# A change to a kernel

A Trainium2 kernel in Tile for eight cores. Each change is traced through the code before it is run; then its result is given, and at the end why.

## The inputs

From the reference program:

~~~python
kernel_name = 'mk_decoder_postln_d1_seqx_r2_db4401'
~~~

The reference program's inputs, by name, type and shape, before any split over the cores:

~~~text
x: bfloat16 [16, 256, 512]
ctx_1024: bfloat16 [16, 256, 512]
L0_attn_ln_gamma: bfloat16 [512]
L0_attn_ln_beta: bfloat16 [512]
L0_attn_Wq: bfloat16 [512, 512]
L0_attn_bq: bfloat16 [512]
L0_attn_Wk: bfloat16 [512, 512]
L0_attn_bk: bfloat16 [512]
L0_attn_Wv: bfloat16 [512, 512]
L0_attn_bv: bfloat16 [512]
L0_attn_Wo: bfloat16 [512, 512]
L0_attn_bo: bfloat16 [512]
L0_xattn_Wq: bfloat16 [512, 1024]
L0_xattn_Wk: bfloat16 [512, 1024]
L0_xattn_Wv: bfloat16 [512, 1024]
L0_xattn_Wo: bfloat16 [1024, 512]
L0_ffn_Wr: bfloat16 [512, 8]
L0_ffn_W1: bfloat16 [8, 512, 2048]
L0_ffn_b1: bfloat16 [8, 2048]
L0_ffn_W2: bfloat16 [8, 2048, 512]
L0_ffn_b2: bfloat16 [8, 512]
~~~

## The kernel

This version passes the check below.

~~~python
import math
import numpy as np
import concourse.bass as bass
import concourse.tile as tile
from concourse import mybir
from concourse.libnrt import CoreAddress, logical_to_physical_core_id
from concourse.replica_groups import get_dma_mask_from_physical
BF = mybir.dt.bfloat16
F32 = mybir.dt.float32
U32 = mybir.dt.uint32
ALU = mybir.AluOpType
ACT = mybir.ActivationFunctionType
P = 128
EPS = 1e-5
def input_shard_spec():
    ax = ("core_a", "core_b", "hbm")
    return {"x": (ax, None, None), "ctx_1024": (ax, None, None)}
def _tables():
    import ml_dtypes
    inv = 1.0 / 10000.0 ** (np.arange(0, 32, 2, dtype=np.float32) / 32.0)
    fr = np.arange(256, dtype=np.float32)[:, None] * inv[None, :].astype(np.float32)
    d = np.arange(P) % 32
    cos = np.cos(fr)[:, d // 2].T
    sin = np.sin(fr)[:, d // 2].T * np.where(d % 2 == 0, -1.0, 1.0)[:, None]
    ident = np.eye(P)
    perm = np.zeros((P, P))
    perm[np.arange(P), np.arange(P) ^ 1] = 1.0
    tab = np.concatenate([ident, perm, cos, cos, sin, sin], axis=1)
    return tab.astype(ml_dtypes.bfloat16)
class Sched:
    BANKS = 8
    def __init__(self):
        self.t = 0.0
        self.busy = {"act": 0.0, "dve": 0.0, "pool": 0.0}
        self.ev = {}
        self.free = []
        self.streams = []
    def pe(self, cost):
        self.t += cost
    def on(self, eng, cost, after=None):
        t = max(self.busy[eng], (self.t if after is None else after) + 0.12) + cost
        self.busy[eng] = t
        return t
    def done(self, t, n=1):
        self.free += [t] * n
    def add(self, gen, prio):
        self.streams.append([prio, gen, 0.0, 0])
        self.streams.sort(key=lambda q: q[0])
        self.step(next(q for q in self.streams if q[1] is gen))
    def step(self, st):
        r = next(st[1], "end")
        if isinstance(r, str):
            self.streams.remove(st)
        else:
            st[2], st[3] = r
    def ready(self, st):
        w = st[2]
        if not isinstance(w, (int, float)):
            w = self.ev.get(w, 1e9)
        if st[3] and len(self.free) >= self.BANKS:
            w = max(w, self.free[st[3] - self.BANKS - 1])
        return w
    def run(self, until=None):
        while self.streams and not (until is not None and until in self.ev):
            rs = [(self.ready(q), q) for q in self.streams]
            go = [q for r, q in rs if r <= self.t + 0.05]
            if not go:
                t = min(r for r, _ in rs)
                assert t < 1e8, [(q[2], q[3]) for q in self.streams]
                self.t = t
                continue
            self.step(go[0])
class Cached:
    def __init__(self, pool):
        self.pool, self.seen = pool, {}
    def tile(self, shape, dt, name):
        if name not in self.seen:
            self.seen[name] = self.pool.tile(shape, dt, name=name)
        return self.seen[name]
class Arena:
    def __init__(self, tiles):
        self.room, self.seen = [[t, 0] for t in tiles], {}
    def cut(self, n):
        for r in self.room:
            if r[1] + n <= 4096:
                r[1] += n
                return r[0][:, r[1] - n:r[1]]
        raise AssertionError(n)
    def tile(self, shape, dt, name, tag=None, bufs=1):
        m = int(np.prod(shape[1:]))
        n = m * (2 if dt == F32 else 1)
        bufs = {"e": 4, "xoT": 2, "aoT": 2}.get(tag, bufs)
        slots = self.seen.setdefault(tag or name, [])
        slots.append(self.cut(n + (-n) % 16) if len(slots) < bufs else slots.pop(0))
        v = slots[-1][0:shape[0], 0:n]
        v = v.bitcast(F32) if dt == F32 else v
        ax = "abcd"[:len(shape) - 1]
        return v.rearrange(f"p ({' '.join(ax)}) -> p {' '.join(ax)}", **dict(zip(ax, shape[1:]))) if len(shape) > 2 else v
class K:
    def __init__(self, tc, ins, outs):
        self.tc, self.nc, self.ins, self.out = tc, tc.nc, ins, outs[0]
        self.safe, self.ch = False, {}
    def run(self):
        tc, nc = self.tc, self.nc
        from contextlib import ExitStack
        with ExitStack() as st:
            self.c = Cached(st.enter_context(tc.sbuf_pool(name="keep", bufs=1)))
            self.wp = st.enter_context(tc.sbuf_pool(name="wts", bufs=8))
            self.wk = st.enter_context(tc.sbuf_pool(name="small", bufs=2))
            self.ps = st.enter_context(tc.psum_pool(name="ps", bufs=2))
            nc.scalar.preload_act_table_set("natural_log_exp_and_others")
            st.enter_context(tc.manual_schedule(engines={mybir.EngineType.PE, mybir.EngineType.Activation}))
            with tc.sbuf_pool(name="attn", bufs=1) as self.a:
                S = self.S = Sched()
                S.t = 3.2
                self.load()
                self.prep()
                self.ln1()
                S.add(self.ctx_k(), 5)
                S.add(self.front(), 0)
                S.add(self.chain_b(0), 1)
                S.add(self.chain_b(1), 2)
                S.add(self.ctx_v(), 3)
                S.run()
            self.f = st.enter_context(tc.sbuf_pool(name="ffn", bufs=1, reuse_waits="tile"))
            self.every = [[self.f.tile([P, 7, 512], BF, name=f"every{b}{t}") for t in range(2)] for b in range(2)]
            self.cc = st.enter_context(tc.collective(
                replica_groups=[list(range(8))],
                shared_outs=[self.every[b][t][:] for b in range(2) for t in range(2)], sems=4))
            cnt = nc.values_load(self.c.seen["ok"][0:1, 0:1], min_val=0, max_val=P)
            with tc.If(cnt < P, preferred_fallthrough_block=False) as bad:
                self.redo()
                self.rest()
            with bad.Else():
                self.rest()
    def rest(self):
        nc = self.nc
        nc.scalar.preload_act_table_set("gelu_and_others")
        S = self.S = Sched()
        self.ch.pop(1, None)
        S.add(self.tail_b1(), 2)
        S.add(self.ffn1(0), 3)
        S.run()
        S.add(self.ffn2(0), 0)
        S.run()
        S.add(self.ffn1(1), 0)
        for t in range(2):
            self.finish(0, t)
        S.run()
        nc.scalar.preload_act_table_set("natural_log_exp_and_others")
        S.add(self.ffn2(1), 0)
        S.run()
    def tail_b1(self):
        for t in range(2):
            self.tq[1, t] = self.tq[1, t][0], 1.5 + t
        yield from self.ln(1, "x2", self.x2T[1])
        yield from self.route(1)
    def redo(self):
        tiles = [t for e in self.ch[0] for w in e for t in w]
        tiles = [t.rearrange("p k f -> p (k f)") for t in tiles]
        tiles += [self.f.tile([P, 4096], BF, name="w2", tag="w2", bufs=6)[:] for _ in range(6)]
        tiles += [self.f.tile([P, 16, 256], BF, name="hT", tag="hT", bufs=4)[:].rearrange("p k f -> p (k f)") for _ in range(4)]
        self.a, self.safe, self.S = Arena(tiles), True, Sched()
        self.load()
        self.prep()
        self.ln1()
        for g in (self.ctx_k(), self.front(), self.ctx_v(), self.chain_b(0), self.chain_b(1)):
            for _ in g:
                pass
        self.safe = False
    def wtile(self):
        if self.safe:
            return self.a.tile([P, 4096], BF, name="w", tag="w", bufs=4)
        return self.wp.tile([P, 4096], BF, name="w", tag="w")
    def load(self):
        nc, c, A, ins = self.nc, self.c, self.a, self.ins
        self.ctx = A.tile([P, 4, 512], BF, name="ctx", tag="cx")
        self.x = A.tile([P, 4, 512], BF, name="x")
        if not self.safe:
            self.tab = nc.inline_tensor(_tables(), "rope_tab")
        tab = self.tab
        self.pm = c.tile([P, 256], BF, name="pm")
        self.cs = A.tile([P, 1024], BF, name="cs")
        nc.scalar.dma_start(out=self.pm[:], in_=tab[:, 0:256])
        self.ident = self.pm[:, 0:128]
        self.perm = self.pm[:, 128:256]
        self.cos = self.cs[:, 0:512]
        self.sin = self.cs[:, 512:1024]
        for b in range(2):
            nc.sync.dma_start(out=self.ctx[:, 2 * b:2 * b + 2, :], in_=ins["ctx_1024"][b].rearrange("(t p) d -> p t d", p=P))
        self.xWk = [None, None]
        wt = self.wtile()
        wv = wt[:].rearrange("p (h k f) -> p h k f", h=2, k=4)
        for h in range(2):
            nc.sync.dma_start(out=wv[:, h], in_=ins["L0_xattn_Wk"][:, h * 512:(h + 1) * 512].rearrange("(k p) f -> p k f", p=P))
            self.xWk[h] = wv[:, h]
            if h == 0:
                for b in range(2):
                    nc.scalar.dma_start(out=self.x[:, 2 * b:2 * b + 2, :], in_=ins["x"][b].rearrange("(t p) d -> p t d", p=P))
        self.vec = A.tile([24, 128], BF, name="vec")
        for i, n in enumerate(["ln_gamma", "ln_beta", "bq", "bk", "bv"]):
            nc.gpsimd.dma_start(out=self.vec[4 * i:4 * i + 4, :], in_=ins["L0_attn_" + n].rearrange("(k p) -> k p", p=P))
        self.bo = A.tile([1, 512], BF, name="bo")
        def ld(eng, ap, k, name=None):
            t = self.wtile() if name is None else A.tile([P, 4096], BF, name=name)
            v = t[:].rearrange("p (k f) -> p k f", k=k)
            eng.dma_start(out=v, in_=ap.rearrange("(k p) f -> p k f", p=P))
            return v
        t1 = self.wtile()
        t2 = self.wtile()
        a = t1[:].rearrange("p (w k f) -> p w k f", w=2, k=4)
        b = t2[:].rearrange("p (w k f) -> p w k f", w=2, k=4)
        self.Wq, self.Wk, self.Wv = a[:, 0], a[:, 1], b[:, 0]
        self.Wo = b[:, 1]
        for dst, n in ((self.Wq, "Wq"), (self.Wk, "Wk"), (self.Wv, "Wv"), (self.Wo, "Wo")):
            nc.sync.dma_start(out=dst, in_=ins["L0_attn_" + n].rearrange("(k p) f -> p k f", p=P))
            if n == "Wq":
                nc.scalar.dma_start(out=self.cs[:], in_=tab[:, 256:1280])
        nc.gpsimd.dma_start(out=self.bo[:], in_=ins["L0_attn_bo"].rearrange("(o f) -> o f", o=1))
        self.xWv = ld(nc.sync, ins["L0_xattn_Wv"], 4)
        self.xWq = ld(nc.sync, ins["L0_xattn_Wq"], 4, "xWq")
        self.xWo = ld(nc.sync, ins["L0_xattn_Wo"], 8, "xWo")
        self.Wrb = A.tile([P, 4, 8], BF, name="Wrb")
        nc.sync.dma_start(out=self.Wrb[:], in_=ins["L0_ffn_Wr"].rearrange("(k p) e -> p k e", p=P))
        self.b1 = c.tile([8, 2048], BF, name="b1")
        nc.sync.dma_start(out=self.b1[:], in_=ins["L0_ffn_b1"][:, :])
        self.b2 = c.tile([8, 512], BF, name="b2")
        nc.sync.dma_start(out=self.b2[:], in_=ins["L0_ffn_b2"][:, :])
        self.rs, self.xs, self.rt, self.tq, self.xqT = ({} for _ in range(5))
        self.x1T = [A.tile([P, 4, 256], BF, name=f"x1T{b}") for b in range(2)]
        self.x2T = [c.tile([P, 4, 256], BF, name=f"x2T{b}") for b in range(2)]
        self.xr = [[c.tile([P, 512], F32, name=f"xr{b}{t}") for t in range(2)] for b in range(2)]
        self.rec = A.tile([P, 4, 32], F32, name="rec")
        rec = [self.rec[:, i, :].rearrange("p (t h) -> p t h", t=2) for i in range(4)]
        self.rec1, self.rec2 = rec[:2], rec[2:]
        self.eps = c.tile([P, 1], F32, name="eps")
        nc.vector.memset(self.eps[:], EPS)
        self.one_r = c.tile([1, P], F32, name="one_r")
        nc.vector.memset(self.one_r[:], 1.0)
        self.one_cb = c.tile([P, 1], BF, name="one_cb")
        nc.vector.memset(self.one_cb[:], 1.0)
        self.one_rb = c.tile([1, P], BF, name="one_rb")
        nc.vector.memset(self.one_rb[:], 1.0)
    def fix(self, name, shape, dt=F32):
        return self.c.tile(shape, dt, name=name)
    def ln_sums(self, src, mv=None):
        nc = self.nc
        st = self.wk.tile([P, 6], F32, name="st", tag="st", bufs=4)
        mv = self.wk.tile([P, 2], F32, name="mv", tag="mv", bufs=4) if mv is None else mv
        nc.vector.bn_stats(st[:], src)
        nc.vector.bn_aggr(mv[:], st[:])
        return mv
    def ln_rstd(self, mv, rs=None):
        nc = self.nc
        rs = self.wk.tile([P, 2], F32, name="rs", tag="rs", bufs=6) if rs is None else rs
        nc.scalar.activation(rs[:, 0:1], mv[:, 1:2], ACT.Ln, bias=self.eps[:])
        nc.scalar.activation(rs[:, 0:1], rs[:, 0:1], ACT.Exp, scale=-0.5)
        return rs
    def ln_rstd_dve(self, mv, rs=None):
        nc = self.nc
        rs = self.wk.tile([P, 2], F32, name="rs", tag="rs", bufs=6) if rs is None else rs
        w = self.wk.tile([P, 4], F32, name="nw", tag="nw", bufs=4)
        v, h, y = w[:, 0:1], w[:, 1:2], w[:, 2:3]
        I32 = mybir.dt.int32
        nc.vector.tensor_scalar(v, mv[:, 1:2], EPS, None, op0=ALU.add)
        nc.vector.tensor_scalar(w[:, 3:4].bitcast(I32), v.bitcast(I32), 1, None, op0=ALU.arith_shift_right)
        nc.vector.tensor_scalar(y.bitcast(I32), w[:, 3:4].bitcast(I32), -1, 0x5F3759DF, op0=ALU.mult, op1=ALU.add)
        nc.vector.tensor_scalar(h, v, -0.5, None, op0=ALU.mult)
        t = w[:, 3:4]
        for i in range(3):
            nc.vector.scalar_tensor_tensor(t, y, h, y, op0=ALU.mult, op1=ALU.mult)
            nc.vector.scalar_tensor_tensor(rs[:, 0:1] if i == 2 else y, t, 1.5, y, op0=ALU.add, op1=ALU.mult)
        return rs
    def ln_stats(self, src, dve=False):
        mv = self.ln_sums(src)
        return mv, self.ln_rstd_dve(mv) if dve else self.ln_rstd(mv)
    def mm(self, dt=F32, shape=None):
        return self.ps.tile(shape or [P, 512], dt, name="pb", tag="pb", bufs=8)
    def prep(self):
        nc, c, A = self.nc, self.c, self.a
        self.ctxT = A.tile([P, 4, 512], BF, name="ctxT")
        for t in range(4):
            pt = self.mm(BF, [P, 4, 128])
            for k in range(4):
                nc.tensor.transpose(pt[:, k, :], self.ctx[:, t, k * 128:(k + 1) * 128], self.ident)
            nc.scalar.copy(self.ctxT[:, :, t * 128:(t + 1) * 128], pt[:])
    def ln1(self):
        nc, c, A = self.nc, self.c, self.a
        xh = A.tile([P, 4, 512], BF, name="xh", tag="cx")
        for t in range(4):
            mv, rs = self.ln_stats(self.x[:, t, :])
            nc.vector.tensor_scalar(xh[:, t, :], self.x[:, t, :], mv[:, 0:1], rs[:, 0:1], op0=ALU.subtract, op1=ALU.mult)
        self.xh = xh
        self.Wr = c.tile([P, 4, 8], F32, name="Wr")
        nc.gpsimd.tensor_copy(self.Wr[:], self.Wrb[:])
    def front(self):
        nc, A, S = self.nc, self.a, self.S
        yield 12.5, 1
        xh = self.xh
        pv = self.mm(BF, [P, 20])
        nc.tensor.transpose(pv[:], self.vec[0:20, :], self.ident[0:20, 0:20])
        self.col = A.tile([P, 20], F32, name="col")
        nc.vector.tensor_copy(self.col[:], pv[:])
        self.bvc = A.tile([P, 4], BF, name="bvc")
        nc.vector.tensor_copy(self.bvc[:], pv[:, 16:20])
        S.pe(0.1)
        S.done(S.on("dve", 0.2))
        self.xnT = A.tile([P, 4, 512], BF, name="xnT")
        for k in range(4):
            yield 0, 1
            pt = self.mm(BF, [P, 512])
            for t in range(4):
                nc.tensor.transpose(pt[:, t * 128:(t + 1) * 128], xh[:, t, k * 128:(k + 1) * 128], self.ident)
            nc.vector.tensor_scalar(self.xnT[:, k, :], pt[:], self.col[:, k:k + 1], self.col[:, 4 + k:5 + k], op0=ALU.mult, op1=ALU.add)
            S.pe(0.27)
            tx = S.on("dve", 0.6)
            S.done(tx)
        self.qT = [A.tile([P, 512], BF, name=f"qT{m}") for m in range(4)]
        self.kT = [A.tile([P, 512], BF, name=f"kT{m}") for m in range(4)]
        pend = []
        def rope(qb, dst, name):
            p2 = self.mm()
            nc.tensor.matmul(p2[:], lhsT=self.perm, rhs=qb[:], start=True, stop=True)
            t1 = A.tile([P, 512], BF, name="t1", tag="t1", bufs=2)
            nc.gpsimd.tensor_tensor(t1[:], qb[:], self.cos, ALU.mult)
            t2 = A.tile([P, 512], BF, name="t2", tag="t2", bufs=2)
            nc.vector.tensor_tensor(t2[:], p2[:], self.sin, ALU.mult)
            nc.vector.tensor_tensor(dst[:], t1[:], t2[:], ALU.add)
            S.pe(0.26)
            S.done(S.on("dve", 0.6))
            S.ev[name] = S.on("dve", 0.4) + 0.15
        tm = tx
        for m in range(4):
            for W, dst, bc, name in ((self.Wq, self.qT[m], 8, ("q", m)), (self.Wk, self.kT[m], 12, ("k", m))):
                yield tm, 1
                p = self.mm()
                for k in range(4):
                    nc.tensor.matmul(p[:], lhsT=W[:, k, m * 128:(m + 1) * 128], rhs=self.xnT[:, k, :], start=(k == 0), stop=(k == 3))
                qb = A.tile([P, 512], BF, name="qb", tag="qb", bufs=3)
                nc.scalar.activation(qb[:], p[:], ACT.Identity, bias=self.col[:, bc + m:bc + m + 1])
                S.pe(1.05)
                tq = S.on("act", 0.48)
                S.done(tq)
                if pend:
                    yield pend[0][3], 1
                    rope(*pend.pop()[:3])
                pend.append((qb, dst, name, tq))
            if m == 0:
                yield from self.vproj()
        yield pend[0][3], 1
        rope(*pend.pop()[:3])
        yield from self.brow()
    def ctx_k(self):
        nc, A, S = self.nc, self.a, self.S
        self.xkT = [A.tile([P, 512], BF, name=f"xkT{m}") for m in range(8)]
        self.xv = [A.tile([P, 2, 16, 65], BF, name=f"xv{b}") for b in range(2)]
        for m in range(8):
            yield 6.3, 1
            p = self.mm()
            for k in range(4):
                nc.tensor.matmul(p[:], lhsT=self.xWk[m // 4][:, k, (m % 4) * 128:(m % 4 + 1) * 128], rhs=self.ctxT[:, k, :], start=(k == 0), stop=(k == 3))
            nc.scalar.copy(self.xkT[m][:], p[:])
            S.pe(1.2)
            S.done(S.on("act", 0.48))
        for b in range(2):
            nc.gpsimd.memset(self.xv[b][:, :, :, 64:65], 1.0)
        S.ev["xk"] = S.t + 0.7
    def ctx_v(self):
        nc, S = self.nc, self.S
        yield "xk", 1
        for t in range(4):
            for h in range(2):
                yield 19.5, 1
                p = self.mm()
                for k in range(4):
                    nc.tensor.matmul(p[:], lhsT=self.ctxT[:, k, t * 128:(t + 1) * 128], rhs=self.xWv[:, k, h * 512:(h + 1) * 512], start=(k == 0), stop=(k == 3))
                nc.vector.tensor_copy(self.xv[t // 2][:, t % 2, h * 8:(h + 1) * 8, 0:64], p[:].rearrange("p (h d) -> p h d", h=8))
                S.pe(1.05)
                tx = S.on("dve", 0.6)
                S.done(tx)
            if t % 2:
                S.ev["xv", t // 2] = tx
    def vproj(self):
        nc, A, S = self.nc, self.a, self.S
        self.v = [A.tile([P, 16, 33], BF, name=f"v{t}") for t in range(4)]
        for t in range(4):
            nc.gpsimd.memset(self.v[t][:, :, 32:33], 1.0)
        for t in range(4):
            yield 0, 1
            p = self.mm()
            for k in range(4):
                nc.tensor.matmul(p[:], lhsT=self.xnT[:, k, t * 128:(t + 1) * 128], rhs=self.Wv[:, k, :], start=(k == 0), stop=(k == 3))
            nc.scalar.copy(self.v[t][:, :, 0:32], p[:].rearrange("p (h d) -> p h d", h=16))
            S.pe(1.05)
            tx = S.on("act", 0.48)
            S.done(tx)
            S.ev["v", t] = tx
    def brow(self):
        nc, A, S = self.nc, self.a, self.S
        yield 0, 1
        pb = self.mm()
        for k in range(4):
            nc.tensor.matmul(pb[0:1, :], lhsT=self.bvc[:, k:k + 1], rhs=self.Wo[:, k, :], start=(k == 0), stop=(k == 3))
        br = self.br = A.tile([1, 512], F32, name="br")
        nc.vector.tensor_tensor(br[:], pb[0:1, :], self.bo[:], ALU.add)
        S.pe(1.05)
        tx = S.on("dve", 0.6)
        S.done(tx)
        yield tx, 1
        pbb = self.mm()
        nc.tensor.matmul(pbb[:], lhsT=self.one_r[:], rhs=br[:], start=True, stop=True)
        S.pe(0.9)
        for t in range(4):
            nc.vector.scalar_tensor_tensor(self.xr[t // 2][t % 2][:], self.x[:, t, :], 2.0, pbb[:], op0=ALU.mult, op1=ALU.add)
            tx = S.on("dve", 0.66)
        S.done(tx)
    def chain_b(self, b):
        S = self.S
        yield from self.attn(b)
        yield from self.ln(b, "x1", self.x1T[b])
        yield from self.xq(b)
        yield from self.xattn(b)
        if b == 0:
            yield from self.ln(b, "x2", self.x2T[b])
            yield from self.route(b)
    def attn(self, b):
        nc, A, S = self.nc, self.a, self.S
        sc_ = 1.0 / math.sqrt(32.0)
        o = b * 256
        ao = [A.tile([P, 2, 256], BF, name=f"ao{b}{i}") for i in range(2)]
        rec = self.rec1[b]
        es, aoT = {}, {}
        def S_(i):
            m, pr = i // 2, i % 2
            if self.safe:
                e = A.tile([P, 2, 512], BF, name="e", tag="e", bufs=5)
                for j in range(2):
                    r = pr * 64 + 32 * j
                    self.safe_e(e[:, j, :], self.qT[m][r:r + 32, o:o + 256], self.kT[m][r:r + 32, o:o + 256], r, 32, sc_, False,
                                {(0, 0): 0, (0, 1): 128, (1, 1): 256})
                es[i] = e, 0.0
                return
            s = [self.ps.tile([P, 512], F32, name="pb", tag="pb", bufs=8) for _ in range(2)]
            for kb in range(2):
                for j in range(2):
                    r = pr * 64 + 32 * j
                    n0 = 128 * kb
                    nc.tensor.matmul(s[j][:, kb * 256:kb * 256 + 256 - n0],
                                     lhsT=self.kT[m][r:r + 32, o + kb * 128:o + kb * 128 + 128],
                                     rhs=self.qT[m][r:r + 32, o + n0:o + 256],
                                     start=True, stop=True, tile_position=(r, 0))
            e = A.tile([P, 2, 512], BF, name="e", tag="e", bufs=5)
            S.pe(0.35)
            for j in range(2):
                nc.scalar.activation(e[:, j, 0:384], s[j][:, 0:384], ACT.Exp, scale=sc_)
                tx = S.on("act", 0.372)
            S.done(tx, 2)
            d = e[:].rearrange("p j (c q) -> p j c q", c=2)[:, :, :, 0:128]
            nc.gpsimd.affine_select(d, d, pattern=[[0, 2], [0, 2], [1, 128]], compare_op=ALU.is_ge, fill=0.0, base=0, channel_multiplier=-1)
            es[i] = e, S.on("pool", 0.56, tx)
        def AV(m):
            av = self.ps.tile([P, 2, 4, 33], F32, name="pb", tag="pb", bufs=8)
            for g in range(4):
                e, j = es[2 * m + g // 2][0], g % 2
                h = m * 4 + g
                nc.tensor.matmul(av[:, 0, g, :], lhsT=e[:, j, 0:128], rhs=self.v[2 * b][:, h, :], start=True, stop=True)
                nc.tensor.matmul(av[:, 1, g, :], lhsT=e[:, j, 128:256], rhs=self.v[2 * b][:, h, :], start=True, stop=False)
                nc.tensor.matmul(av[:, 1, g, :], lhsT=e[:, j, 256:384], rhs=self.v[2 * b + 1][:, h, :], start=False, stop=True)
            rc = rec[:, :, m * 4:m * 4 + 4]
            nc.vector.reciprocal(rc, av[:, :, :, 32])
            nc.vector.tensor_tensor(ao[m // 2][:, :, m % 2 * 128:m % 2 * 128 + 128].rearrange("p t (h d) -> p t h d", h=4),
                                    av[:, :, :, 0:32], rc.unsqueeze(3).to_broadcast([P, 2, 4, 32]), ALU.mult)
            S.pe(0.33)
            S.on("dve", 0.15)
            tx = S.on("dve", 0.36)
            S.done(tx)
            return tx
        def T(i):
            pt = self.mm(BF, [P, 2, 2, 128])
            for t in range(2):
                for k in range(2):
                    nc.tensor.transpose(pt[:, t, k, :], ao[i][:, t, k * 128:(k + 1) * 128], self.ident)
            aoT[i] = A.tile([P, 2, 2, 128], BF, name="aoT", tag="aoT", bufs=4)
            nc.vector.tensor_copy(aoT[i][:], pt[:])
            S.pe(0.27)
            tx = S.on("dve", 0.6)
            S.done(tx)
            return tx
        yield ("v", 2 * b + 1), 0
        for m in range(4):
            yield ("q", m), 0
            yield ("k", m), 2
            S_(2 * m)
            yield 0, 2
            S_(2 * m + 1)
            if m:
                yield es[2 * m - 1][1], 1
                tx = AV(m - 1)
                if m == 3:
                    yield tx, 1
                    T(0)
        yield es[7][1], 1
        tx = AV(3)
        yield tx, 1
        tx = T(1)
        for t in range(2):
            yield tx, 1
            p = self.mm()
            for k in range(4):
                nc.tensor.matmul(p[:], lhsT=aoT[k // 2][:, t, k % 2, :], rhs=self.Wo[:, k, :], start=(k == 0), stop=(k == 3))
            S.pe(1.05)
            self.add(b, t, p)
    def add(self, b, t, p):
        nc, S = self.nc, self.S
        xf, rs = self.xr[b][t], self.rs.get((b, t))
        if rs is None:
            nc.vector.tensor_tensor(xf[:], p[:], xf[:], ALU.add)
        else:
            nc.vector.scalar_tensor_tensor(xf[:], xf[:], rs[:, 0:1], p[:], op0=ALU.mult, op1=ALU.add)
        S.done(S.on("dve", 0.66))
        self.tq[b, t] = self.ln_sums(xf[:], self.fix(f"mv{b}{t}", [P, 2])), S.on("dve", 0.75)
    def ln(self, b, name, xT):
        nc, S = self.nc, self.S
        out = []
        late = name == "x2" and b == 1
        for t in range(2):
            mv, tx = self.tq[b, t]
            yield tx, 0
            if late:
                rs = self.ln_rstd_dve(mv, self.fix(f"rs{name}{b}{t}", [P, 2]))
                ta = S.on("dve", 1.3, tx)
            else:
                rs = self.ln_rstd(mv, self.fix(f"rs{name}{b}{t}", [P, 2]))
                ta = S.on("act", 0.5, tx)
            self.rs[b, t] = rs
            xb = self.wk.tile([P, 512], BF, name="xb", tag="xb", bufs=4)
            xf = self.xr[b][t]
            nc.vector.tensor_scalar(xb[:], xf[:], mv[:, 0:1], rs[:, 0:1], op0=ALU.subtract, op1=ALU.mult)
            td = S.on("dve", 0.4, ta) + (3.0 if late else 0.0)
            out.append((xb, td))
        self.xs[b] = out[0][0], out[1][0]
        self.xst = td
        for t in range(2):
            xb, td = out[t]
            yield td, 1
            pt = self.mm(BF, [P, 4, 128])
            for k in range(4):
                nc.tensor.transpose(pt[:, k, :], xb[:, k * 128:(k + 1) * 128], self.ident)
            nc.vector.tensor_copy(xT[:, :, t * 128:(t + 1) * 128], pt[:])
            S.pe(0.27)
            tx = S.on("dve", 0.6)
            S.done(tx)
        S.ev[name, b] = tx
    def xq(self, b):
        nc, A, S = self.nc, self.a, self.S
        xqT = self.xqT[b] = [A.tile([P, 2, 256], BF, name=f"xqT{b}{i}") for i in range(4)]
        for m2 in range(4):
            yield ("x1", b), 1
            p = self.mm(F32, [P, 2, 256])
            for j in range(2):
                m = 2 * m2 + j
                for k in range(4):
                    nc.tensor.matmul(p[:, j, :], lhsT=self.xWq[:, k, m * 128:(m + 1) * 128], rhs=self.x1T[b][:, k, :], start=(k == 0), stop=(k == 3))
            nc.vector.tensor_copy(xqT[m2][:], p[:])
            S.pe(1.05)
            tx = S.on("dve", 0.6)
            S.done(tx)
            S.ev["xq", b, m2] = tx
    def xattn(self, b):
        nc, A, S = self.nc, self.a, self.S
        o = b * 256
        xo = A.tile([P, 2, 2, 512], BF, name="xo", tag=("xnT", "ctxT")[b])
        xo = [xo[:, i] for i in range(2)]
        rec = self.rec2[b]
        es, xoT = {}, {}
        def S_(m):
            if self.safe:
                e = A.tile([P, 2, 512], BF, name="e", tag="e", bufs=5)
                for j in range(2):
                    r = 64 * j
                    self.safe_e(e[:, j, :], self.xqT[b][m // 2][r:r + 64, m % 2, :], self.xkT[m][r:r + 64, o:o + 256], r, 64, 0.125, True,
                                {(kb, t): kb * 256 + t * 128 for kb in range(2) for t in range(2)})
                es[m] = e, 0.0
                return
            s = [self.ps.tile([P, 512], F32, name="pb", tag="pb", bufs=8) for _ in range(2)]
            for kb in range(2):
                for j in range(2):
                    r = 64 * j
                    nc.tensor.matmul(s[j][:, kb * 256:kb * 256 + 256],
                                     lhsT=self.xkT[m][r:r + 64, o + kb * 128:o + kb * 128 + 128],
                                     rhs=self.xqT[b][m // 2][r:r + 64, m % 2, :],
                                     start=True, stop=True, tile_position=(r, 0))
            S.pe(0.4)
            e = A.tile([P, 2, 512], BF, name="e", tag="e", bufs=5)
            for j in range(2):
                nc.scalar.activation(e[:, j, :], s[j][:], ACT.Exp, scale=0.125)
                tx = S.on("act", 0.48)
            S.done(tx, 2)
            nc.gpsimd.affine_select(e[:, :, 128:256], e[:, :, 128:256], pattern=[[0, 2], [-1, 128]], compare_op=ALU.is_ge, fill=0.0, base=0, channel_multiplier=1)
            nc.gpsimd.affine_select(e[:, :, 256:384], e[:, :, 256:384], pattern=[[0, 2], [1, 128]], compare_op=ALU.is_ge, fill=0.0, base=0, channel_multiplier=-1)
            es[m] = e, S.on("pool", 0.65, tx)
        def AV(m):
            e = es[m][0]
            av = self.ps.tile([P, 2, 2, 65], F32, name="pb", tag="pb", bufs=8)
            for j in range(2):
                for t in range(2):
                    for kb in range(2):
                        nc.tensor.matmul(av[:, t, j, :], lhsT=e[:, j, kb * 256 + t * 128:kb * 256 + t * 128 + 128], rhs=self.xv[b][:, kb, 2 * m + j, :], start=(kb == 0), stop=(kb == 1))
            rc = rec[:, :, 2 * m:2 * m + 2]
            nc.vector.reciprocal(rc, av[:, :, :, 64])
            nc.vector.tensor_tensor(xo[m // 4][:, :, m % 4 * 128:m % 4 * 128 + 128].rearrange("p t (h d) -> p t h d", h=2),
                                    av[:, :, :, 0:64], rc.unsqueeze(3).to_broadcast([P, 2, 2, 64]), ALU.mult)
            S.pe(0.28)
            S.on("dve", 0.15)
            tx = S.on("dve", 0.36)
            S.done(tx)
            return tx
        def T(i):
            pt = self.mm(BF, [P, 2, 4, 128])
            for t in range(2):
                for k in range(4):
                    nc.tensor.transpose(pt[:, t, k, :], xo[i][:, t, k * 128:(k + 1) * 128], self.ident)
            xoT[i] = A.tile([P, 2, 4, 128], BF, name="xoT", tag="xoT", bufs=3)
            nc.vector.tensor_copy(xoT[i][:], pt[:])
            S.pe(0.52)
            tx = S.on("dve", 1.1)
            S.done(tx)
            return tx
        yield ("xv", b), 0
        for m in range(8):
            yield ("xq", b, m // 2), 2
            S_(m)
            if m > 1:
                yield es[m - 2][1], 1
                tx = AV(m - 2)
                if m == 5:
                    yield tx, 1
                    T(0)
        for m in (6, 7):
            yield es[m][1], 1
            tx = AV(m)
        S.ev[f"exp{b}"] = S.t
        if b == 1 and not self.safe:
            self.flag()
        yield tx, 1
        tx = T(1)
        for t in range(2):
            yield tx, 1
            p = self.mm()
            for k in range(8):
                nc.tensor.matmul(p[:], lhsT=xoT[k // 4][:, t, k % 4, :], rhs=self.xWo[:, k, :], start=(k == 0), stop=(k == 7))
            S.pe(2.1)
            self.add(b, t, p)
            if b == 1 and t == 0 and not self.safe:
                self.okp = self.mm(F32, [P, 2])
                nc.tensor.matmul(self.okp[0:1, 0:1], lhsT=self.c.seen["flagb"][:], rhs=self.one_cb[:], start=True, stop=True)
                nc.vector.tensor_copy(self.fix("ok", [1, 1], mybir.dt.int32)[:], self.okp[0:1, 0:1])
                S.done(S.on("dve", 0.2))
    def flag(self):
        nc = self.nc
        f = self.fix("flag", [P, 4])
        fb = self.fix("flagb", [P, 1], BF)
        X = mybir.AxisListType.XY
        nc.vector.tensor_reduce(f[:, 0:1], self.rec[:], X, ALU.min)
        nc.vector.tensor_reduce(f[:, 1:2], self.rec[:], X, ALU.max)
        nc.vector.tensor_scalar(f[:, 2:3], f[:, 0:1], 1e-30, None, op0=ALU.is_gt)
        nc.vector.scalar_tensor_tensor(fb[:], f[:, 1:2], 1e30, f[:, 2:3], op0=ALU.is_lt, op1=ALU.mult)
    def safe_e(self, e, q, k, r, n, scale, window, place):
        nc, A = self.nc, self.a
        for t in range(2):
            p = self.mm(F32, [P, 256])
            nc.tensor.matmul(p[:], lhsT=q[:, t * 128:t * 128 + 128], rhs=k, start=True, stop=True, tile_position=(r, 0))
            sb = A.tile([P, 256], F32, name="sb", tag="t1", bufs=2)
            nc.vector.tensor_copy(sb[:], p[:])
            if window:
                for sg in (1, -1):
                    nc.gpsimd.affine_select(sb[:], sb[:], pattern=[[-sg, 256]], compare_op=ALU.is_ge, fill=-3e38, base=128 + sg * t * 128, channel_multiplier=sg)
            else:
                nc.gpsimd.affine_select(sb[:], sb[:], pattern=[[-1, 256]], compare_op=ALU.is_ge, fill=-3e38, base=t * 128, channel_multiplier=1)
            mx = A.tile([P, 2], F32, name="mx", tag="mx")
            nc.vector.tensor_reduce(mx[:, 0:1], sb[:], mybir.AxisListType.X, ALU.max)
            nc.vector.tensor_scalar(sb[:], sb[:], mx[:, 0:1], None, op0=ALU.subtract)
            eb = A.tile([P, 256], BF, name="eb", tag="qb", bufs=3)
            nc.scalar.activation(eb[:], sb[:], ACT.Exp, scale=scale)
            pt = self.mm(BF, [P, 2, 128])
            for kb in range(2):
                nc.tensor.transpose(pt[:, kb, :], eb[:, kb * 128:kb * 128 + 128], self.ident)
            for kb in range(2):
                if (kb, t) in place:
                    c = place[kb, t]
                    nc.vector.tensor_copy(e[:, c:c + 128], pt[:, kb, :])
    def route(self, b):
        nc, wk, S = self.nc, self.wk, self.S
        slack = 1.5 * b
        yield self.xst, 1
        pp = self.mm(F32, [P, 4])
        for k in range(4):
            for t in range(2):
                nc.tensor.matmul(pp[:, k:k + 1], lhsT=self.xs[b][t][:, k * 128:(k + 1) * 128], rhs=self.one_cb[:], start=(t == 0), stop=(t == 1))
        pool = wk.tile([P, 4], F32, name="pool", tag="pool")
        nc.vector.tensor_scalar(pool[:], pp[:], 1.0 / 256.0, None, op0=ALU.mult)
        S.pe(0.45)
        tx = S.on("dve", 0.1)
        S.done(tx)
        yield tx + 0.1 + slack, 1
        pl = self.mm(F32, [1, 8])
        for k in range(4):
            nc.tensor.matmul(pl[:], lhsT=pool[:, k:k + 1], rhs=self.Wr[:, k, :], start=(k == 0), stop=(k == 3))
        lg = wk.tile([1, 8], F32, name="lg", tag="lg")
        nc.vector.tensor_copy(lg[:], pl[:])
        top = wk.tile([1, 8], F32, name="top", tag="top")
        idx = wk.tile([1, 8], U32, name="idx", tag="idx")
        nc.vector.max(top[:], lg[:])
        nc.vector.max_index(idx[:], top[:], lg[:])
        w = wk.tile([1, 4], F32, name="w01", tag="w01")
        nc.vector.tensor_tensor(w[:, 2:3], top[:, 1:2], top[:, 0:1], ALU.subtract)
        if b == 0:
            nc.scalar.activation(w[:, 3:4], w[:, 2:3], ACT.Exp)
            nc.vector.tensor_scalar(w[:, 2:3], w[:, 3:4], 1.0, None, op0=ALU.add)
            nc.vector.reciprocal(w[:, 0:1], w[:, 2:3])
            nc.vector.tensor_tensor(w[:, 1:2], w[:, 3:4], w[:, 0:1], ALU.mult)
        else:
            nc.scalar.activation(w[:, 3:4], w[:, 2:3], ACT.Tanh, scale=0.5)
            nc.vector.tensor_scalar(w[:, 0:1], w[:, 3:4], -0.5, 0.5, op0=ALU.mult, op1=ALU.add)
            nc.vector.tensor_scalar(w[:, 1:2], w[:, 3:4], 0.5, 0.5, op0=ALU.mult, op1=ALU.add)
        oh = wk.tile([1, 3, 8], BF, name="oh", tag="oh")
        wr = wk.tile([1, 2, 8], F32, name="wr", tag="wr")
        for j in range(2):
            nc.vector.tensor_scalar(oh[:, j, :], lg[:], top[:, j:j + 1], None, op0=ALU.is_equal)
            nc.vector.tensor_scalar(wr[:, j, :], lg[:], top[:, j:j + 1], w[:, j:j + 1], op0=ALU.is_equal, op1=ALU.mult)
        nc.vector.tensor_tensor(oh[:, 2, :], wr[:, 0, :], wr[:, 1, :], ALU.add)
        S.pe(0.4)
        tx = S.on("dve", 0.15)
        S.done(tx)
        yield tx + 2.6 + slack, 1
        p8 = self.mm(F32, [8, 2 + 128])
        for j in range(2):
            nc.tensor.matmul(p8[:, j:j + 1], lhsT=oh[:, j, :], rhs=self.one_rb[:, 0:1], start=True, stop=True)
        nc.tensor.matmul(p8[:, 2:130], lhsT=oh[:, 2, :], rhs=self.one_rb[:], start=True, stop=True)
        o8 = wk.tile([8, 130], BF, name="o8", tag="o8")
        nc.vector.tensor_copy(o8[:], p8[:])
        S.pe(0.2)
        tx = S.on("dve", 0.2)
        S.done(tx)
        yield tx + slack, 1
        pb1 = self.mm(F32, [P, 16, 2])
        for f in range(16):
            nc.tensor.matmul(pb1[:, f, :], lhsT=self.b1[:, f * 128:(f + 1) * 128], rhs=o8[:, 0:2], start=True, stop=True)
        b1s = self.fix(f"b1s{b}", [P, 16, 2])
        nc.vector.tensor_copy(b1s[:], pb1[:])
        S.pe(0.45)
        tx = S.on("dve", 0.15)
        S.done(tx)
        yield tx + slack, 1
        pw = self.mm(F32, [P, 2])
        nc.tensor.matmul(pw[:], lhsT=self.one_r[:], rhs=w[:, 0:2], start=True, stop=True)
        wb = self.fix(f"wb{b}", [P, 2])
        nc.vector.tensor_copy(wb[:], pw[:])
        S.pe(0.2)
        tx = S.on("dve", 0.1)
        S.done(tx)
        yield tx + slack, 1
        pb2 = self.mm()
        nc.tensor.matmul(pb2[:], lhsT=o8[:, 2:130], rhs=self.b2[:], start=True, stop=True)
        for t in range(2):
            xf = self.xr[b][t]
            nc.vector.scalar_tensor_tensor(xf[:], xf[:], self.rs[b, t][:, 0:1], pb2[:], op0=ALU.mult, op1=ALU.add)
            tx = S.on("dve", 0.6)
        S.pe(0.26)
        S.done(tx)
        self.rt[b] = (idx, b1s, wb)
        self.load_ffn(b)
        S.ev[f"routed{b}"] = S.t
        S.ev[f"W{b}"] = S.t + 5.0
    def load_ffn(self, b):
        nc = self.nc
        idx, b1s, wb = self.rt[b]
        es = [nc.sync.value_load(idx[0:1, j:j + 1], min_val=0, max_val=7) for j in range(2)]
        ch = self.ch.get(b)
        if ch is None:
            if b == 0:
                ws = [self.wtile()[:] for _ in range(8)]
            else:
                ws = [self.f.tile([P, 4096], BF, name="w2", tag="w2", bufs=6)[:] for _ in range(6)]
                ws += [t.rearrange("p k f -> p (k f)") for t in self.ch[0][0][0]]
            ch = [[[ws[4 * i + 2 * j + h].rearrange("p (k f) -> p k f", k=(4, 8)[i]) for h in range(2)] for i in range(2)] for j in range(2)]
        for i, (name, k) in enumerate((("L0_ffn_W1", 4), ("L0_ffn_W2", 8))):
            for j in range(2):
                for h in range(2):
                    v = ch[j][i][h]
                    src = self.ins[name][bass.ds(es[j], 1)]
                    src = src[:, :, h * 1024:(h + 1) * 1024] if i == 0 else src[:, h * 1024:(h + 1) * 1024, :]
                    nc.sync.dma_start(out=v, in_=src.rearrange("e (k p) f -> p (e k) f", p=P))
        self.ch[b] = ch
    def ffn1(self, b):
        nc, S = self.nc, self.S
        self.hT = getattr(self, "hT", {})
        if b == 0:
            yield 0, 0
        for j in range(2):
            w1 = self.ch[b][j][0]
            h = self.hT[b, j] = self.f.tile([P, 16, 256], BF, name="hT", tag="hT", bufs=4)
            for f2 in range(8):
                yield 0, 1
                s = self.ps.tile([P, 2, 256], F32, name="pb", tag="pb", bufs=8)
                for i in range(2):
                    f = 2 * f2 + i
                    for k in range(4):
                        nc.tensor.matmul(s[:, i, :], lhsT=w1[f // 8][:, k, (f % 8) * 128:(f % 8) * 128 + 128], rhs=self.x2T[b][:, k, :], start=(k == 0), stop=(k == 3))
                S.pe(1.05)
                for i in range(2):
                    f = 2 * f2 + i
                    nc.scalar.activation(h[:, f, :], s[:, i, :], ACT.Gelu, bias=self.rt[b][1][:, f, j:j + 1])
                    tx = S.on("act", 0.27)
                S.done(tx)
    def ffn2(self, b):
        nc, S = self.nc, self.S
        wb = self.rt[b][2]
        ps = {}
        def part(j, t, fs):
            w2 = self.ch[b][j][1]
            if fs[0] == 0:
                ps[t] = self.ps.tile([P, 512], F32, name="pb", tag="pb", bufs=8)
            for f in fs:
                nc.tensor.matmul(ps[t][:], lhsT=self.hT[b, j][:, f, t * 128:(t + 1) * 128], rhs=w2[f // 8][:, f % 8, :], start=(f == 0), stop=(f == 15))
            if fs[-1] == 15:
                acc = self.xr[b][t]
                nc.vector.scalar_tensor_tensor(acc[:], ps[t][:], wb[:, j:j + 1], acc[:], op0=ALU.mult, op1=ALU.add)
                if b == 1 and j == 1:
                    self.finish(1, t)
        if b == 0:
            for j in range(2):
                for h in range(2):
                    for t in range(2):
                        part(j, t, range(8 * h, 8 * h + 8))
        else:
            for t in range(2):
                for j in range(2):
                    part(j, t, range(16))
        S.pe(16.8)
        yield 0, 0
    def finish(self, b, t):
        nc = self.nc
        acc = self.xr[b][t]
        mv, rs = self.ln_stats(acc[:], dve=b == 0)
        y = self.f.tile([P, 512], BF, name="y", tag="y", bufs=4)
        nc.vector.tensor_scalar(y[:], acc[:], mv[:, 0:1], rs[:, 0:1], op0=ALU.subtract, op1=ALU.mult)
        ev = self.every[b][t]
        sem = self.cc.sems[2 * b + t]
        o = self.out.rearrange("(r b) (t p) f -> b t p r f", b=2, p=P)[b, t]
        for arm in self.tc.SwitchCoreId([mybir.EngineType.Pool, mybir.EngineType.SP], n=128):
            rank = arm.logical % 8
            phys = [logical_to_physical_core_id(arm.logical - rank + r, arm.node_id_4) for r in range(8)]
            masks = [get_dma_mask_from_physical(p, phys[0]) for p in phys]
            if rank:
                to = CoreAddress.from_physical(phys[0])
                self.cc.remote_dma(ev[:, rank - 1, :], y[:], remote_sem=sem, pid=to.pnc, routing_id=to.rid, dma_engine_mask=masks[rank])
            else:
                self.cc.wait_entry_barrier(synchronizes=[])
                self.cc.wait_inc(sem, sum(m.bit_count() for m in masks[1:]), acquire=[ev[:]])
                nc.sync.dma_start(out=o[:, 0], in_=y[:])
                nc.sync.dma_start(out=o[:, 1:8], in_=ev[:])
def kernel(tc, ins, outs):
    K(tc, ins, outs).run()
~~~

## The check

Each version is built for the chip and then run in the instruction-level simulator with its race detector on. The run must end, and the outputs must be finite and agree with the reference within bounds. A version can fail by a data race, a semaphore race, a deadlock, NaN or inf, wrong values, a read of memory that it has not written, or a refusal by the build. The simulator fills memory that was never written with NaN and refuses most reads of bytes that still belong to an earlier tile. Tile gives a tile its slot at its first write; tiles of one tag take their slots in the order in which the code first writes them, while other ready work may be reordered; a deadlock over slots is found when the kernel is built.

## Change 1, to the kernel above

~~~diff
--- before.py
+++ after.py
@@ -128,7 +128,7 @@
                 replica_groups=[list(range(8))],
                 shared_outs=[self.every[b][t][:] for b in range(2) for t in range(2)], sems=4))
             cnt = nc.values_load(self.c.seen["ok"][0:1, 0:1], min_val=0, max_val=P)
-            with tc.If(cnt < P, preferred_fallthrough_block=False) as bad:
+            with tc.If(cnt < P + 1, preferred_fallthrough_block=False) as bad:
                 self.redo()
                 self.rest()
             with bad.Else():
~~~

### Trace

1. The diff has one hunk, in `K.run`. `cnt < P` becomes `cnt < P + 1` in the `tc.If`. No buffer, bank, semaphore, tag or shape changes; only the branch choice does.

2. Which branch runs? `cnt = nc.values_load(self.c.seen["ok"][0:1, 0:1], min_val=0, max_val=P)` bounds the count to 0..128. `flag` sets one flag per partition and a matmul against `one_cb` sums them. Healthy inputs give 128: 128 < 128 was false, so `Else` ran; 128 < 129 is true, so `redo()` then `rest()` runs on every core. Whether the builder folds an always-true comparison is not printed. Both arms were already built, so slots and instruction legality inside them are unchanged. The question becomes whether `redo` computes the right thing.

3. What memory does `redo` use? `tiles = [t for e in self.ch[0] for w in e for t in w]` takes the eight "wts" tiles holding the FFN weights of batch 0. Call them C0..C7: C0, C1 are W1 halves of expert slot 0, C2, C3 its W2 halves, C4..C7 the same for slot 1. Six w2 tiles and four hT tiles follow. `Arena.cut` is first-fit from C0.

4. Cuts in `load()` by hand, in bf16 elements:
   - ctx 2048 and x 2048 fill C0; cs goes to C1[0:1024].
   - The first `wtile` (xWk) takes C2.
   - vec goes to C1[1024:1152], bo to C1[1152:1664].
   - t1 takes C3, t2 takes C4, so `self.Wo = b[:, 1]` is the upper half of C4.
   - xWv takes C5, xWq takes C6, xWo takes C7.
   - Wrb goes to C1[1664:1696], x1T0 to C1[1696:2720], x1T1 to C1[2720:3744].
   - rec is F32 [P,4,32], 256 bf16 slots, at C1[3744:4000].

   C0..C7 are therefore nearly all live scratch.

5. When are C0..C7 given back to the FFN weights? `redo` drains `(self.ctx_k(), self.front(), self.ctx_v(), self.chain_b(0), self.chain_b(1))` in that order. `chain_b(0)` ends with `yield from self.route(b)`, which calls `self.load_ffn(b)`. There `ch = self.ch.get(b)` is not None for b = 0, so the eight DMAs `nc.sync.dma_start(out=v, ...)` write FFN weights over all of C0..C7. Only afterwards is `chain_b(1)` traced.

6. Could ordering rescue this? Tile follows RAW, WAR and WAW in traced order: the DMAs wait for `chain_b(0)`'s readers, and `chain_b(1)` waits for the DMAs. That makes the overwrite deterministic rather than racing, so no data race follows from it.

7. First effect, batch 1. `attn(1)` reads `rhs=self.Wo[:, k, :]` from C4, now W1 of slot 1; `xq(1)` reads `self.xWq` from C6, `xattn(1)` reads `self.xWo` from C7, both now W2 weights. These are written, finite bytes, so batch 1 becomes finite but wrong.

8. Second effect, batch 0. `chain_b(1)` writes into C1 after the weights landed: `ln` writes x1T1 at C1[2720:3744], and `nc.vector.reciprocal(rc, ...)` writes F32 into rec1[1] and rec2[1], at C1[3808:3872] and C1[3936:4000]. Does anything reload C1? `rest` runs `ffn1(0)` with `w1 = self.ch[b][j][0]` and no new load for b = 0. So C1 is read as W1 half 1: offset 3808 is k = 3, columns 736 to 799, and 3936 gives columns 864 to 927.

9. What do those bytes hold as bf16? Each F32 reciprocal gives a high half, an ordinary value, and a low half, which is arbitrary mantissa bits. There are 64 reciprocals per partition, 8192 low halves in all. A low half has its eight exponent bits all ones about once in 256, so about 32 are expected, nearly all NaN patterns. The columns fall in f = 13 and f = 14, which `ffn1(0)` uses as lhsT. One NaN weight makes a whole row of hT NaN through `ACT.Gelu`, and `ffn2(0)` contracts over that row, so every output of batch 0 becomes NaN.

10. Other places. `ch.pop(1, None)` lets batch 1 reload w2 tiles afresh; w2 and hT are retaken with equal bufs. The exp table set is still the first preloaded one in `redo`. The collective calls in `finish` are unchanged. These raise nothing.

11. Forecast: the always-taken fallback overwrites its own scratch and then corrupts loaded weights. Wrong values for batch 1 are certain; F32 bits read as bf16 weights make NaN in batch 0 all but certain, and NaN shows ahead of a tolerance comparison. NaN ranks first, wrong values second.

Verdict before the run: it produces NaN or inf (chance of passing: 5 in 100).

### Result

The version produced NaN or inf.

~~~text
concourse.bass_interp.WorkerFailure: Worker process crashed during simulation: 1 (exit code 1), 2 (exit code 1), 3 (exit code 1), 4 (exit code 1), 5 (exit code 1), 6 (exit code 1), 7 (exit code 1), 8 (exit code 1)
Worker 1 raised bass_rust.NonfiniteError: the PE array's copy of I-4711's weights has 6 nan elements, 0.03662109375%
(The other workers' errors are in this exception's `raised`, and on stderr.)
~~~

## Trying a fix

Steps 5, 8 and 9 found it: I-4711's 6 nan elements are 0.0366% of one 128×128 W1 block, holding batch 1's reciprocals. The repair must put `load_ffn(0)` after all scratch use; draining `chain_b(1)` first also preserves batch 1's `Wo`, `xWq` and `xWo`.

~~~diff
--- before.py
+++ after.py
@@ -165,5 +165,5 @@
         self.prep()
         self.ln1()
-        for g in (self.ctx_k(), self.front(), self.ctx_v(), self.chain_b(0), self.chain_b(1)):
+        for g in (self.ctx_k(), self.front(), self.ctx_v(), self.chain_b(1), self.chain_b(0)):
             for _ in g:
                 pass
~~~

`chain_b(1)` needs nothing from `chain_b(0)`, and `ctxT` is dead once `ctx_v` ends. The two chains cut equal sizes in equal order, so the arena total does not grow. The weight DMAs now follow every scratch reader, and `rest` reads only kept tiles. The remaining risk is a second fault in the seldom-run `safe_e` path, such as masking or accuracy, which the NaN hid; it looks small. Chance of passing: 87 in 100.

The patched version passed the check.

The run confirms the fallback within bounds, though the patched version was not run on a chip. The patch cures the fault and keeps the always-taken branch; it gives up issuing batch 0's loads before `chain_b(1)`. "`rest` reads only kept tiles" is false: it also reads the `self.ch[0]` weights. The message names no line, so its tie to the reciprocals is only likely.

## Why change 1 failed

The deciding rule comes from the code: scratch in a borrowed tile must be dead before that tile's final contents are loaded. The original kernel had the same order in `redo`, protected only because the `Else` arm ran at a full count.

On a chip, not run, the harm is the same by the code: weights overwritten in dependency order give wrong results.

The trace in hindsight. The forecast was right, for the right cause. Steps 5 and 8 decided it.

Step 9 is false where it says "The columns fall in f = 13 and f = 14": columns 896 to 927 belong to f = 15, since 7 × 128 = 896. Step 8's list also leaves out mx, which is cut at C1[4064:4080] after col and bvc and is rewritten by `safe_e`; its first F32 lies in columns 992 and 993, also f = 15. Steps 8 and 10 leave out one reload of C1: `load_ffn(1)` in `rest` takes C0 and C1 again, through `self.ch[0][0][0]`, for W2 of batch 1. It does not rescue `ffn1(0)`, since the patched version gives right values only if that load is traced after `ffn1(0)` has read C0 and C1.

The result settles that NaN is met first, in PE weights. The wrong values of step 7 were never compared, because the run stopped first; the patched version removes that fault too.

To carry over. When a change makes a fallback run that borrows weight tiles as scratch, find where the weights are reloaded into them and check that every scratch write and read of those tiles comes earlier in traced order.
